# A change to a kernel

A Trainium2 kernel in raw Bass. Each change is traced through the code before it is run; then its result is given, and at the end why.

## The inputs

From the reference program:

~~~python
kernel_name = 'mk_seq_preln_d2_jaxref_r8_4417a1'
~~~

The reference program's inputs, by name, type and shape:

~~~text
L0_attn_x: float32 [2, 1024, 128]
L0_attn_ln1_g: float32 [2, 128]
L0_attn_ln1_b: float32 [2, 128]
L0_attn_ln2_g: float32 [2, 128]
L0_attn_ln2_b: float32 [2, 128]
L0_attn_wq: float32 [2, 128, 128]
L0_attn_bq: float32 [2, 128]
L0_attn_wk: float32 [2, 128, 128]
L0_attn_bk: float32 [2, 128]
L0_attn_wv: float32 [2, 128, 128]
L0_attn_bv: float32 [2, 128]
L0_attn_wo: float32 [2, 128, 128]
L0_attn_w1: float32 [2, 128, 512]
L0_attn_b1: float32 [2, 512]
L0_attn_w2: float32 [2, 512, 128]
L0_ffn_wqkv: float32 [2, 128, 1536]
L0_ffn_q_scale: float32 [2, 64]
L0_ffn_k_scale: float32 [2, 64]
L0_ffn_wo: float32 [2, 512, 128]
L0_ffn_ln_g: float32 [2, 128]
L0_ffn_ln_b: float32 [2, 128]
L0_ffn_w1: float32 [2, 128, 682]
L0_ffn_b1: float32 [2, 682]
L0_ffn_w2: float32 [2, 341, 128]
L0_ffn_b2: float32 [2, 128]
L1_attn_qkv_w: float32 [128, 384]
L1_attn_qkv_b: float32 [384]
L1_attn_rq_w: float32 [128, 32]
L1_attn_rq_b: float32 [32]
L1_attn_rkv_w: float32 [128, 64]
L1_attn_rkv_b: float32 [64]
L1_attn_rout_w: float32 [32, 128]
L1_attn_rout_b: float32 [128]
L1_attn_out_w: float32 [128, 128]
L1_attn_out_b: float32 [128]
L1_attn_gl_w: float32 [8, 1]
L1_attn_gr_w: float32 [8, 1]
L1_ffn_Wr: float32 [128, 64]
L1_ffn_br: float32 [64]
L1_ffn_Wup: float32 [64, 128, 32]
L1_ffn_bup: float32 [64, 32]
L1_ffn_Wgate: float32 [64, 128, 32]
L1_ffn_bgate: float32 [64, 32]
L1_ffn_Wdown: float32 [64, 32, 128]
L1_ffn_bdown: float32 [64, 128]
~~~

## The kernel

This version passes the check below. Parts that the changes do not touch are left out, as marked.

~~~python
from collections import namedtuple
from contextlib import ExitStack
import numpy as np
import concourse.bass as bass
from concourse import mybir
P = 128
T = 2048
SEQ = 1024
NB = T // SEQ
NT = T // P
TPS = SEQ // P
CH = 512
NCH = T // CH
# ... lines 14 to 20 left out
E = 64
# ... lines 22 to 31 left out
U16 = mybir.dt.uint16
# ... lines 33 to 36 left out
def build(nc, a, out):
    ctx = ExitStack()
    with ctx, nc.allow_non_contiguous_dma(reason="biases as columns, one element per partition"):
        uses = {}
        def sb(name, shape, dt=F32, stack=ctx):
            uses[name] = uses.get(name, 0) + 1
            return stack.enter_context(nc.sbuf_tensor(name if uses[name] == 1 else f"{name}_{uses[name]}", shape, dt))
        groups = {}
        def sems(phase, names, stack=ctx):
            if (phase, stack) not in groups:
                groups[phase, stack] = [stack.enter_context(nc.semaphore(f"{phase}_{n}")) for n in names.split()]
            return groups[phase, stack]
        def clear(group):
            nums = sorted(s.num for s in group)
            first = nums[0]
            for n, after in zip(nums, nums[1:] + [None]):
                if after != n + 1:
                    nc.gpsimd.sem_clear(range(first, n + 1))
                    first = after
        def chain(eng, sem, base=0):
# ... lines 57 to 62 left out
        psb = ctx.enter_context(nc.psum_tensor("psb", [P, 8, CH], F32))
        X = sb("X", [P, T])
        H = sb("H", [P, T])
        XL = sb("XL", [P, T])
# ... lines 67 to 69 left out
        warm = sb("warm", [P, 1])
        centre = sb("centre", [P, P])
        centres = [sb(f"centre{i}", [P, P]) for i in range(2)]
        eps = sb("eps", [P, 1])
        bank = [psb[:, i, :] for i in range(8)]
        def cs(c):
            return slice(c * CH, (c + 1) * CH)
        loaded, turned, kept, made = sems("start", "loaded turned kept made")
# ... lines 78 to 81 left out
                def _(sp):
                    sp.dma_start(ident[:], a["c_ident"]).then_inc(loaded, 16)
                    sp.dma_start(xtok[:], a["L0_attn_x"].rearrange("b (n p) d -> p (b n) d", p=P)).then_inc(loaded, 16)
# ... lines 85 to 101 left out
                def _(pe):
                    pe.wait_ge(loaded, 32)
                    for c in range(NCH):
                        for j in range(4):
                            last = pe.transpose(psb[:, c, j * P:(j + 1) * P], xtok[:, 4 * c + j, :], ident[:])
                        last.then_inc(turned, 1)
            clear([loaded, turned, kept, made])
        Stage = namedtuple("Stage", "flags fetch side multiply activate combine")
        def layer_norm(tag, src, dst, gain=None, bias=None, loads=None, shift=False, add=None, shifted=None, then=None):
            g = loaded, moved, centred, squared, held, var_rdy, std_rdy, inv, spread, scaled, normed = sems(
                f"norm{'even' if int(tag[1:]) % 2 == 0 else 'odd'}", "loaded moved centred squared held var_rdy std_rdy inv spread scaled normed")
            with ExitStack() as st:
# ... lines 114 to 116 left out
                with nc.Block() as block:
                    if loads is not None:
                        @block.sync
                        def _(sp):
                            sp.wait_ge(loaded, loads(sp, loaded))
                    if then is not None:
                        @block.sync
                        def _(sp):
                            then.fetch(sp)
                        if then.side is not None:
                            @block.gpsimd
                            def _(pool):
                                then.side(pool)
                    @block.tensor
                    def _(pe):
# ... lines 132 to 146 left out
                        def distribute(c):
                            pe.wait_ge(inv, c // 2 + 1)
                            if c >= 2:
                                pe.wait_ge(scaled, c - 1)
                            for j in range(4):
                                t = 4 * c + j
                                last = pe.matmul(psb[:, 6 + c % 2, j * P:(j + 1) * P], rstd[:, t:t + 1].broadcast_to([P, P]), ident[:], start=True, stop=True)
                            last.then_inc(spread, 1)
                        if add is not None:
# ... lines 156 to 160 left out
                        deviate(2)
                        average(1)
                        deviate(3)
                        average(2)
                        distribute(0)
# ... lines 166 to 172 stand in the diff
                        if shifted is not None:
                            for i in range(6):
                                pe.matmul(psb[:, 0, 0:P], centre[:], ident[:], start=True, stop=True)
                    @block.scalar
                    def _(act):
                        act.activation(warm[:], eps[:, 0:1], ACT.Sqrt)
# ... lines 179 to 181 left out
                        def root(h):
                            act.wait_ge(var_rdy, 2 * h + 2)
                            act.activation(rstd[:, 8 * h:8 * h + 8], psb[:, 4 + h, 0:8], ACT.Sqrt, bias=eps[:, 0:1]).then_inc(std_rdy, 1)
# ... lines 185 to 190 left out
                        def finish(c):
                            act.wait_ge(scaled, c + 1)
                            act.activation(dst[:, cs(c)], dst[:, cs(c)], ACT.Identity, bias=bias).then_inc(normed, 1)
# ... lines 194 to 198 left out
                        if shifted is not None:
                            for c in range(NCH):
                                act.wait_ge(scaled, c + 1)
                                shift_upper(act, dst, shifted, c)
                    if shifted is not None:
                        @block.gpsimd
                        def _(pool):
                            for c in range(NCH):
                                pool.wait_ge(scaled, c + 1)
                                shift_lower(pool, dst, shifted, c)
                    @block.vector
                    def _(dve):
# ... lines 211 to 213 left out
                        def hold(c):
# ... lines 215 to 217 left out
                            else:
                                dve.tensor_scalar(xc[:, cs(c)], bank[c], gain, None, ALU.mult).then_inc(held, 1)
                        def scale(c):
                            dve.wait_ge(spread, c + 1)
                            dve.wait_ge(held, c + 1)
                            dve.tensor_tensor(dst[:, cs(c)], xc[:, cs(c)], psb[:, 6 + c % 2, :], ALU.mult).then_inc(scaled, 1)
# ... lines 224 to 243 left out
            g = summed, added = sems("project", "summed added")
            with nc.Block() as block:
                @block.tensor
                def _(pe):
                    for c in range(NCH):
                        for j, w in enumerate(weights):
                            last = pe.matmul(bank[c], w, sources[j][:, cs(c)], start=(j == 0), stop=(j == len(weights) - 1))
                        last.then_inc(summed, 1)
                @block.vector
                def _(dve):
                    for c in range(NCH):
                        dve.wait_ge(summed, c + 1)
                        dve.tensor_tensor(dst[:, cs(c)], dst[:, cs(c)], bank[c], ALU.add).then_inc(added, 1)
# ... lines 257 to 277 left out
                    def _(sp):
                        sp.wait_ge(loaded, loads(sp, loaded))
                    @block.gpsimd
                    def _(pool):
                        for u in range(NU):
                            p = pr[:, u % NP, :]
                            pool.wait_ge(exped, u + 1)
                            pool.wait_ge(inverted, u + 1)
                            pool.tensor_tensor(p, p, rs[:, u % 2:u % 2 + 1].broadcast_to([P, SEQ]), ALU.mult).then_inc(scaled, 1)
# ... lines 287 to 386 left out
        def window_attention(tag, Q, K, V, VS, masks, prs, pt, scale, weights, dst):
# ... lines 388 to 393 left out
            with ExitStack() as st:
# ... lines 395 to 403 left out
                with nc.Block() as block:
                    @block.gpsimd
                    def _(pool):
                        for n in range(NG):
                            p = prs[n % NP]
                            pool.wait_ge(inverted, n + 1)
                            pool.wait_ge(exped, n + 1)
                            pool.tensor_tensor(p, p, rs[:, n % 2, :].unsqueeze(2).broadcast_to([P, HW, P]), ALU.mult).then_inc(scaled, 1)
                    @block.tensor
                    def _(pe):
                        def scores(n):
# ... lines 415 to 423 left out
                            for k in range(HW // 2):
                                for odd in range(2):
                                    for h in range(2):
# ... lines 427 to 429 left out
                                        last = pe.matmul(psb[64 * odd:64 * odd + 64, 2 * (n % 2) + h, k * P:(k + 1) * P], Q[r, j, q:q + 64],
                                                         K[r, j, o:o + P], start=False, stop=True, tile_position=(64 * h, 64 * odd),
                                                         skip_group_check=True)
# ... lines 433 to 455 left out
                        def project(c):
                            pe.wait_ge(exped, NG - 1 + c // 2)
                            pe.wait_ge(normed, 4 * c + 4)
                            for j, w in enumerate(weights):
                                last = pe.matmul(bank[c], w, Q[:, j, cs(c)], start=(j == 0), stop=(j == len(weights) - 1), skip_group_check=True)
                            last.then_inc(summed, 1)
# ... lines 462 to 499 left out
                        def add(c):
                            dve.wait_ge(summed, c + 1)
                            dve.tensor_tensor(dst[:, cs(c)], dst[:, cs(c)], bank[c], ALU.add).then_inc(added, 1)
# ... lines 503 to 633 left out
        def local_attention(tag, K, QM, VM, MT, masks, minus, ident2, halves, scale, result, bias, acc):
# ... lines 635 to 638 left out
            with ExitStack() as st:
# ... lines 640 to 646 left out
                with nc.Block() as block:
# ... lines 648 to 664 left out
                    def _(pe):
# ... lines 666 to 691 left out
                        def mix(k):
# ... lines 693 to 696 left out
                            for u in range(2):
                                h = 2 * half + u
                                for c in range(2):
                                    for j in range(4):
                                        r = slice(64 * c, 64 * c + 64)
                                        last = pe.matmul(vview(n, c)[32 * j:32 * j + 32, half, :], VM[r, n, h * P + 32 * j:h * P + 32 * j + 32],
                                                         pt[r, k % NP, j, u, :], start=(h == 0), stop=(h == 3), tile_position=(64 * c, 32 * j),
                                                         skip_group_check=True)
# ... lines 705 to 713 left out
                    def _(act):
                        for k in range(NG):
                            for side in range(2):
                                two = slice(2 * side, 2 * side + 2)
                                act.wait_ge(scored, 2 * k + side + 1)
                                if k >= NP:
                                    act.wait_ge(mixed, k - NP + 1)
                                act.activation(pt[:, k % NP, two, :, :], sview[:, two, :, :], ACT.Exp, scale=scale).then_inc(exped, 1)
                    @block.vector
                    def _(dve):
                        def add(n):
                            dve.wait_ge(mixed, 2 * n + 2)
                            for c in range(2):
                                w = BROAD if (n + 1) % TPS else P - 64 * c
                                x = acc[:, :, n * P + 64 * c:n * P + 64 * c + w]
                                if c:
                                    dve.wait_ge(added, 2 * n + 1)
                                dve.tensor_tensor(x, x, vview(n, c)[:, :, 0:w], ALU.add).then_inc(added, 1)
                        def norm(n):
                            own, total = (both[:, n % 2, i, :] for i in range(2))
# ... lines 734 to 752 left out
        fst = ctx.enter_context(ExitStack())
# ... lines 754 to 804 left out
        HEADS, DH = 2, 64
        with ExitStack() as st:
# ... lines 807 to 830 left out
            for l in range(LAYERS):
                with ExitStack() as sa:
# ... lines 833 to 841 left out
                    with ExitStack() as sc:
                        qf = sb("A_qf", [P, 2, CH], stack=sc)
                        kf = sb("A_kf", [P, 2, CH], stack=sc)
                        def fetch(sp):
                            sp.wait_ge(loaded, issue(sp, loaded, ffn_weights(l)))
                        def multiply(pe, ready, distribute):
# ... lines 848 to 863 left out
                        def combine(dve, scale):
# ... lines 865 to 886 left out
                        def side(pool):
# ... lines 888 to 891 left out
                        def activate(act, finish):
# ... lines 893 to 906 left out
                        layer_norm("n1", H, XL, g1[:, 0:1], b1n[:, 0:1],
                                   then=Stage(g, fetch, side, multiply, activate, combine))
# ... lines 909 to 912 left out
                g = loaded, hid_rdy, sloped, sig_rdy, hid_out, sum_rdy, added, tabled = sems("A4", "loaded hid_rdy sloped sig_rdy hid_out sum_rdy added tabled", st)
                with ExitStack() as sa:
                    sg = sb("A_sg", [P, 2, CH], stack=sa)
                    hb = sb("A_hb", [P, 2, CH], stack=sa)
                    def fetch(sp):
                        if l + 1 < LAYERS:
                            sp.wait_ge(loaded, issue(sp, loaded, attention_weights(l + 1)))
                    def side(pool):
                        rope_tables(pool, tabled)
                    def multiply(pe, ready, distribute):
# ... lines 923 to 927 left out
                        for u in range(4 * NCH):
                            c, j = divmod(u, 4)
                            if j == 0:
                                pe.wait_ge(ready, c + 1)
                            if u >= 4:
                                pe.wait_ge(hid_out, u - 3)
                            pe.matmul(bank[u % 4], w1[:, j * P:(j + 1) * P], XL[:, cs(c)], start=True, stop=True).then_inc(hid_rdy, 1)
# ... lines 935 to 939 left out
                    def activate(act, finish):
# ... lines 941 to 943 left out
                        for u in range(4 * NCH):
# ... lines 945 to 947 left out
                            act.activation(sg[:, u % 2, :], bank[u % 4], ACT.Sigmoid, bias=bhs[:, u % 4:u % 4 + 1],
                                           scale=1.702).then_inc(sig_rdy, 1)
                            if u < 3:
                                finish(1 + u)
                    def combine(dve, scale):
                        dve.tensor_scalar(bhs[:], bh[:], 1.702, None, ALU.mult).then_inc(sloped, 1)
                        def add(c):
                            dve.wait_ge(sum_rdy, 4 * c + 4)
                            dve.tensor_tensor(H[:, cs(c)], H[:, cs(c)], bank[4 + c], ALU.add).then_inc(added, 1)
                        scale(2)
                        for u in range(4 * NCH):
                            if u == 1:
                                scale(3)
# ... lines 961 to 964 left out
                                                     in1=sg[:, u % 2, :], op0=ALU.add, op1=ALU.mult).then_inc(hid_out, 1)
                            if u >= 5 and u % 4 == 1:
                                add(u // 4 - 1)
                        add(NCH - 1)
                    layer_norm("n2", H, XL, g2[:, 0:1], b2n[:, 0:1],
# ... lines 970 to 975 stand in the diff
                with ExitStack() as sa:
                    QT = sb("F_Q", [P, 4, T], stack=sa)
                    KT = sb("F_K", [P, 4, P + T], stack=sa)
                    V = sb("F_V", [P, NT, HEADS, DH], stack=sa)
                    VS = sb("F_VS", [P, NT, HEADS, DH], stack=sa)
                    g = (loaded, zeroed, staged, made, squared, v_kept, summed, rooted, inv, roped, unit, turned, q_kept, k_kept,
                         dstep, v_moved) = sems("F1", "loaded zeroed staged made squared v_kept summed rooted inv roped unit "
                                                "turned q_kept k_kept dstep v_moved", st)
                    with ExitStack() as sc, nc.Block() as block:
                        hs = XL
# ... lines 986 to 993 left out
                        def _(sp, l=l):
                            issue(sp, loaded, hidden_weights(l))
                            for n in range(NT):
                                sp.wait_ge(v_kept, n + 1)
                                if n + 1 < NT:
                                    sp.dma_start(VS[0:HALF, n + 1, :, :], V[HALF:P, n, :, :]).then_inc(v_moved, 16)
                                sp.dma_start(VS[HALF:P, n, :, :], V[0:HALF, n, :, :]).then_inc(v_moved, 16)
                            sp.wait_ge(loaded, 16 * (6 + 2 * len(FFN_BLOCKS)))
                            sp.wait_ge(v_moved, 16 * (2 * NT - 1))
                        @block.gpsimd
                        def _(pool):
# ... lines 1005 to 1007 left out
                            pool.memset(VS[0:HALF, 0, :, :], 0.0).then_inc(zeroed, 1)
                            def finish(n, o, first):
# ... lines 1010 to 1013 left out
                                pool.tensor_tensor(rs[:, o, :].rearrange("p (h d) -> p h d", d=DH), rs[:, o, :].rearrange("p (h d) -> p h d", d=DH),
                                                   rn[:, o, :].unsqueeze(2).broadcast_to([P, 2 * HEADS, DH]), ALU.mult).then_inc(unit, 1)
# ... lines 1016 to 1080 left out
                        def _(act):
                            def stage(n, o):
                                act.activation(hst[:, o, :], hs[:, ds(n * P, P)], ACT.Copy).then_inc(staged, 1)
                            def tile(n, o, first, last):
# ... lines 1085 to 1088 left out
                                act.activation(V[:, ds(n, 1), :, :].rearrange("p o h d -> p (o h d)"), bank[4], ACT.Copy).then_inc(v_kept, 1)
# ... lines 1090 to 1093 left out
                            def keep(n):
                                act.wait_ge(turned, n + 1)
                                act.activation(QT[:, :, ds(n * P, P)], bank[5].rearrange("p (j n) -> p j n", n=P), ACT.Copy).then_inc(q_kept, 1)
                                act.activation(KT[:, :, ds(P + n * P, P)], bank[6].rearrange("p (j n) -> p j n", n=P), ACT.Copy).then_inc(k_kept, 1)
                            act.activation(warm[:], eps[:, 0:1], ACT.Sqrt)
                            act.wait_ge(zeroed, 1)
# ... lines 1100 to 1113 left out
                    clear(g)
                    window_attention("F2", QT, KT, V, VS, mask, [u.rearrange("p (w n) -> p w n", n=P) for u in (XL[:, 0:2 * CH], XL[:, 2 * CH:T])]
                                     + [raw[:, o, :, :].rearrange("p s (w n) -> p (s w) n", n=P) for o in range(2)],
                                     tab[:, :, :, :].rearrange("p o s (w n) -> p o (s w) n", n=P), 8.0,
                                     [F_wo[:, j, :] for j in range(4)], H)
# ... lines 1119 to 1124 stand in the diff
                    NJ = len(FFN_BLOCKS)
                    NU = NCH * NJ
                    def fetch(sp):
                        if more:
                            issue(sp, drawn, table_parts(l + 1))
                            sp.wait_ge(loaded, issue(sp, loaded, window_weights(l + 1)))
                    def side(pool):
                        pool.wait_ge(drawn, 16 * 3)
                        rope_tables(pool, tabled)
                        pool.wait_ge(tabled, 1)
# ... lines 1135 to 1140 stand in the diff
                            m = FFN_BLOCKS[j][1]
                            pe.wait_ge(hid_out, u + 1)
                            pe.matmul(bank[4 + c], F_w2[0:m, j, :], hb[0:m, u % 2, :], start=(j == 0), stop=(j == NJ - 1)).then_inc(sum_rdy, 1)
                        for u in range(NU):
                            c, j = divmod(u, NJ)
                            o, m = FFN_BLOCKS[j]
                            if j == 0:
                                pe.wait_ge(ready, c + 1)
                            if u >= 2:
                                pe.wait_ge(hid_out, u - 1)
                            pe.matmul(psb[0:m, 2 * (u % 2), :], F_w1[:, FFN_HID + o:FFN_HID + o + m], XL[:, cs(c)], start=True, stop=True).then_inc(g_rdy, 1)
                            pe.matmul(psb[0:m, 2 * (u % 2) + 1, :], F_w1[:, o:o + m], XL[:, cs(c)], start=True, stop=True).then_inc(a_rdy, 1)
                            if u in (0, 1):
                                distribute(2 + u)
# ... lines 1155 to 1157 left out
                        if more:
                            for _ in range(10):
                                pe.matmul(psb[:, 0, 0:P], centre[:], ident[:], start=True, stop=True)
                    def activate(act, finish):
                        act.activation(warm[:], eps[:, 0:1], ACT.Gelu)
                        finish(0)
                        for u in range(NU):
# ... lines 1165 to 1169 left out
                            act.activation(gl[0:m, u % 2, :], psb[0:m, 2 * (u % 2), :], ACT.Gelu, bias=bag[0:m, 3 + j:4 + j]).then_inc(gelu_rdy, 1)
# ... lines 1171 to 1175 left out
                        if more:
                            act.wait_ge(added, NCH)
                            shift_upper(act, H, XL, NCH - 1)
                    def combine(dve, scale):
                        def add(c):
                            dve.wait_ge(sum_rdy, NJ * c + NJ)
                            dve.scalar_tensor_tensor(out=H[:, cs(c)], in0=bank[4 + c], scalar=bo[:, 0:1], in1=H[:, cs(c)],
                                                     op0=ALU.add, op1=ALU.add).then_inc(added, 1)
                            if more and c % 2 == 0:
                                dve.memset(XL[P // 2:P, c * CH:c * CH + 1], 0.0)
                        scale(2)
                        for u in range(NU):
                            j = u % NJ
                            m = FFN_BLOCKS[j][1]
                            if u == 1:
                                scale(3)
                            dve.wait_ge(gelu_rdy, u + 1)
                            dve.wait_ge(a_rdy, u + 1)
                            if u >= 2:
                                dve.wait_ge(sum_rdy, u - 1)
                            dve.scalar_tensor_tensor(out=hb[0:m, u % 2, :], in0=psb[0:m, 2 * (u % 2) + 1, :], scalar=bag[0:m, j:j + 1],
                                                     in1=gl[0:m, u % 2, :], op0=ALU.add, op1=ALU.mult).then_inc(hid_out, 1)
                            if u > NJ and u % NJ == 1:
# ... lines 1199 to 1206 stand in the diff
        with ExitStack() as st:
            wqkv = sb("G_wqkv", [P, 3 * P], stack=st)
            wrq = sb("G_wrq", [P, LD], stack=st)
            wrkv = sb("G_wrkv", [P, 2 * LD], stack=st)
            wrout = sb("G_wrout", [P, P], stack=st)
            wout = sb("G_wout", [P, P], stack=st)
            bqkv = sb("G_bqkv", [P, 3], stack=st)
            brq = sb("G_brq", [P, 1], stack=st)
            brkv = sb("G_brkv", [P, 2], stack=st)
            brout, bout, gl, gr = (sb(f"G_c{n}", [P, 1], stack=st) for n in range(4))
            rows = sb("G_rows", [P, 8], stack=st)
# ... lines 1218 to 1227 stand in the diff
                         (brout[:], a["L1_attn_rout_b"].rearrange("(p o) -> p o", o=1)),
                         (bout[:], a["L1_attn_out_b"].rearrange("(p o) -> p o", o=1))]
                for c in range(NCH):
                    r = slice(LD * c, LD * c + LD)
                    parts += [(wrout[r, :], a["L1_attn_rout_w"]), (brq[r, :], a["L1_attn_rq_b"].rearrange("(p o) -> p o", o=1)),
                              (brkv[r, :], a["L1_attn_rkv_b"].rearrange("(j p) -> p j", p=LD))]
# ... lines 1234 to 1319 stand in the diff
            g = (loaded, pooled, rq_rdy, proj, rq_out, keyed, valued, scored, maxed, split, turned, moved, rescored, exped, mixed,
                 inverted, normed, emptied) = sems(
                "G3", "loaded pooled rq_rdy proj rq_out keyed valued scored maxed split turned moved rescored exped mixed "
                "inverted normed emptied", st)
            with ExitStack() as sa, nc.Block() as block:
                lbits = sb("G_lbits", [P, P + TPS * 2 * LAT + 2 * P], BF16, stack=sa)
                own = sb("G_lown", [P, 2, LD], stack=sa)
                pool_t = sb("G_pool", [P, NB, 2, LAT], stack=sa)
                rq = sb("G_rq", [P, CH], stack=sa)
                rk = sb("G_rk", [P, NB * LAT], stack=sa)
                rkz = sb("G_rkz", [P, NB, LH, LAT], stack=sa)
                rvz = sb("G_rvz", [P, NB, 2, LD], stack=sa)
# ... lines 1332 to 1334 left out
                mt = sb("G_lmt", [P, CH], BF16, stack=sa)
                pr = sb("G_lpr", [P, 2, T], stack=sa)
                inv = sb("G_linv", [P, CH], stack=sa)
# ... lines 1338 to 1341 left out
                def _(sp):
                    sp.dma_start(lbits[:].bitcast(U16), a["c_lbits"]).then_inc(loaded, 16)
                    sp.dma_start(own[:], a["c_lown"].rearrange("p (o n) -> p o n", o=2)).then_inc(loaded, 16)
                @block.gpsimd
                def _(pool):
                    pool.memset(parts[:], 0.0).then_inc(emptied, 1)
                @block.vector
                def _(dve):
# ... lines 1350 to 1355 left out
                    dve.tensor_scalar(rk[:], psb[:, 5, 0:NB * LAT], brkv[:, 0:1], None, ALU.add).then_inc(keyed, 1)
                    dve.wait_ge(keyed, 1)
                    dve.tensor_tensor(rkz[:, :, :, :], rk[:, :].rearrange("p (b l) -> p b l", b=NB).unsqueeze(2).broadcast_to([P, NB, LH, LAT]),
                                      rows[:, 0:LH].unsqueeze(1).unsqueeze(3).broadcast_to([P, NB, LH, LAT]), ALU.mult).then_inc(keyed, 1)
                    dve.wait_ge(loaded, 32)
                    dve.wait_ge(proj, 2)
                    dve.tensor_tensor(rvz[:, :, :, :], psb[:, 6, 0:NB * LD].rearrange("p (b n) -> p b n", b=NB).unsqueeze(2).broadcast_to([P, NB, 2, LD]),
                                      own[:, :, :].unsqueeze(1).broadcast_to([P, NB, 2, LD]), ALU.mult).then_inc(valued, 1)
# ... lines 1364 to 1389 left out
                def _(pe):
# ... lines 1391 to 1441 left out
                    for o in range(2):
                        pe.wait_ge(exped, o + 1)
                        for i in range(2):
                            for c in range(NCH):
                                w = own[:, o, :] if i else rvz[:, c // 2, o, :]
                                last = pe.matmul(psb[lane(c), i, :], w, pr[:, o, cs(c)], start=(o == 0), stop=(o == 1),
                                                 tile_position=(0, LD * c), skip_group_check=True)
                    last.then_inc(mixed, 1)
                @block.scalar
                def _(act):
                    act.wait_ge(rq_rdy, 1)
                    act.activation(rq[:], bank[4], ACT.Identity, bias=brq[:, 0:1]).then_inc(rq_out, 1)
                    for o in range(2):
                        act.wait_ge(rescored, o + 1)
                        act.activation(pr[:, o, :], psb[:, 4 * o:4 * o + 4, :].rearrange("p c n -> p (c n)"), ACT.Exp, scale=DH ** -0.5).then_inc(exped, 1)
            clear(g)
            g = rem_rdy, rem, gate_rdy, gate, diff, prod, mixd, out_rdy, added = sems("G4", "rem_rdy rem gate_rdy gate diff prod mixd out_rdy added", st)
            with ExitStack() as sa, nc.Block() as block:
                R = sb("G_R", [P, T], stack=sa)
                gt = sb("G_gt", [P, T], stack=sa)
                D = sb("G_D", [P, T], stack=sa)
                @block.tensor
                def _(pe):
                    for c in range(NCH):
# ... lines 1466 to 1502 stand in the diff
            wr = sb("M_wr", [P, E], stack=st)
            br = sb("M_br", [P, E], stack=st)
            qi = sb("M_qi", [P, 2, NT], stack=st)
            tri = sb("M_tri", [P, P], stack=st)
# ... lines 1507 to 1520 left out
            def issue(sp, sem, parts):
                for d, s in parts:
                    sp.dma_start(d, s).then_inc(sem, 16)
                return 16 * len(parts)
            layer_norm("n6", X, XL, loads=lambda sp, sem: issue(
                sp, sem, [(wr[:], a["L1_ffn_Wr"]), (br[:], a["L1_ffn_br"].rearrange("(o e) -> o e", o=1).broadcast_to([P, E])),
# ... lines 1527 to 1531 left out
            g = (loaded, load0, load1, load2, up_rdy, gate_rdy, silu, gated, built, logit, soft, shifted, exped, scored, turned, lower, upper, kept,
                 compared, ended, summed, spread, less, tied, counted, rstep, folded, chosen, split, based) = sems(
# ... lines 1534 to 1563 left out
            with ExitStack() as sa, nc.Block() as block:
# ... lines 1565 to 1582 left out
                def _(sp):
                    issue(sp, load[2], up_weights(2, 2))
                    issue(sp, loaded, [(bd[:], a["L1_ffn_bdown"])] + down_weights(0, 0) + down_weights(1, 1))
                    for b in range(3, EBLK):
                        sp.wait_ge(gated, (b - 2) * NCH)
                        issue(sp, load[b % 3], up_weights(b, b % 3))
                    sp.wait_ge(loaded, 16 * 5)
                @block.tensor
                def _(pe):
# ... lines 1592 to 1626 left out
                    for m in range(NT):
                        pe.wait_ge(less, m + 1)
                        for n in range(m + 1, NT):
                            pe.matmul(psb[:, 3, n:n + 1], less_b[:, m % 2, n * P:(n + 1) * P], onesb[:], start=(m == 0 and n == 1), stop=False,
                                      skip_group_check=True)
                        pe.wait_ge(tied, m + 1)
                        pe.matmul(psb[:, 3, m:m + 1], tied_b[:, m % 2, :], onesb[:], start=False, stop=(m == NT - 1),
                                  skip_group_check=True).then_inc(counted, 1)
# ... lines 1635 to 1684 left out
                def _(pool):
# ... lines 1686 to 1690 left out
                    for r in range(2):
                        rows = slice(r * E, (r + 1) * E)
# ... lines 1693 to 1811 left out
                def _(pool):
                    pool.memset(every[:], 1.0).then_inc(built, 1)
                @block.sync
                def _(sp):
                    with sp.Fori(1, PAIRS) as i:
                        for o in range(2):
                            sp.wait_ge(down_n, (2 * i + o - 1) * NCH)
                            issue(sp, load[o], down_weights(2 * i + o, o))
# ... lines 1820 to 1899 left out
            def _(pe):
                for c in range(NCH):
                    for j in range(4):
                        n = 4 * c + j
                        last = pe.transpose(psb[:, c, j * P:(j + 1) * P], X[:, n * P:(n + 1) * P], ident[:])
                    last.then_inc(turned, 1)
            @block.vector
            def _(dve):
                for c in range(NCH):
                    dve.wait_ge(turned, c + 1)
                    dve.tensor_copy(xtok[:, 4 * c:4 * c + 4, :], bank[c].rearrange("p (j n) -> p j n", n=P)).then_inc(kept, 1)
            @block.sync
            def _(sp):
                o = out.rearrange("b (n p) d -> p (b n) d", p=P)
                for c in range(NCH):
                    sp.wait_ge(kept, c + 1)
                    sp.dma_start(o[:, 4 * c:4 * c + 4, :], xtok[:, 4 * c:4 * c + 4, :]).then_inc(stored, 16)
                sp.wait_ge(stored, 16 * NCH)
def constants():
# ... lines 1919 to 1948 left out
    own = (x >= i) & (x < P + i)
    row = np.arange(P)[:, None]
    parts = [np.where(own[:, ends], f(0), f(NEG))]
# ... lines 1952 to 1959 left out
    parts = [((np.arange(P)[None, :] // POOL == g) & (g < 8)).astype(f)]
# ... lines 1961 to 1994 left out
~~~

## The check

Each version is built for the chip and then run in the instruction-level simulator with its race detector on. The run must end, and the outputs must be finite and agree with the reference within bounds. A version can fail by a data race, a semaphore race, a deadlock, NaN or inf, wrong values, a read of memory that it has not written, or a refusal by the build. The simulator fills memory that was never written with NaN and refuses most reads of bytes that still belong to an earlier tile.

## Change 1, to the kernel above

~~~diff
--- before.py
+++ after.py
@@ -166,7 +166,7 @@
                         average(3)
                         distribute(1)
                         if then is not None:
-                            then.multiply(pe, normed, distribute)
+                            then.multiply(pe, scaled if gain is None else normed, distribute)
                         else:
                             distribute(2)
                             distribute(3)
@@ -970,6 +970,8 @@
                                then=Stage(g, fetch, side if l + 1 == LAYERS else None, multiply, activate, combine))
         HEADS, DH = 8, 64
         HD = HEADS * DH
+        GH = 8
+        gst = ctx.enter_context(ExitStack())
         with ExitStack() as st:
             layer_norm("n3", X, H, add=H, shifted=XL)
             for l in range(LAYERS):
@@ -1119,6 +1121,9 @@
                 g = loaded, drawn, a_rdy, g_rdy, gelu_rdy, hid_out, sum_rdy, added, tabled = sems(
                     "F4", "loaded drawn a_rdy g_rdy gelu_rdy hid_out sum_rdy added tabled", st)
                 more = l + 1 < LAYERS
+                if not more:
+                    VM = sb("G_V", [P, NT, 4 * (P + GH)], stack=gst)
+                    MT = sb("G_MT", [P, NB, SEQ + P], BF16, stack=gst)
                 with ExitStack() as sa:
                     gl = sb("F_gl", [P, 2, CH], stack=sa)
                     hb = sb("F_hb", [P, 2, CH], stack=sa)
@@ -1135,6 +1140,14 @@
                         for c in range(NCH):
                             pool.wait_ge(added, c + 1)
                             shift_lower(pool, H, XL, c)
+                    def clean(pool):
+                        for c in range(NCH):
+                            pool.memset(VM[:, 4 * c:4 * c + 4, :], 0.0).then_inc(tabled, 1)
+                        pool.wait_ge(tabled, NCH)
+                        for h in range(4):
+                            e = (h + 2) % 4
+                            pool.memset(VM[:, :, h * P:(h + 1) * P].rearrange("p n (q d) -> p n q d", q=4)[:, :, :, e * GH:(e + 1) * GH], 1.0)
+                        pool.memset(MT[:, :, SEQ:SEQ + P], 0.0)
                     def multiply(pe, ready, distribute):
                         def down(u):
                             c, j = divmod(u, NJ)
@@ -1199,8 +1212,7 @@
                                 add(u // NJ - 1)
                         add(NCH - 1)
                     layer_norm("n4", H, XL, lg[:, 0:1], lb[:, 0:1], shift=True,
-                               then=Stage(g, fetch, side if more else None, multiply, activate, combine))
-        fst.close()
+                               then=Stage(g, fetch, side if more else clean, multiply, activate, combine))
         HEADS, DH = 16, 8
         LH = 4
         LD = LH * DH
@@ -1218,10 +1230,9 @@
             same = sb("G_same", [P, P], stack=st)
             GL = sb("G_GL", [P, P], stack=st)
             GR = sb("G_GR", [P, P], stack=st)
-            LT = sb("G_LT", [P, T], stack=st)
-            acc = sb("G_acc", [P, 2, T], stack=st)
+            LT = H
             LO = sb("G_LO4", [P, CH], stack=st)
-            def loads(sp, sem):
+            def weights():
                 parts = [(wqkv[:], a["L1_attn_qkv_w"]), (wrq[:], a["L1_attn_rq_w"]), (wrkv[:], a["L1_attn_rkv_w"]),
                          (wout[:], a["L1_attn_out_w"]), (rows[:], a["c_rows"]), (same[:], a["c_same"]),
                          (bqkv[:], a["L1_attn_qkv_b"].rearrange("(j p) -> p j", p=P)),
@@ -1234,86 +1245,77 @@
                 for t, n in ((gl, "gl_w"), (gr, "gr_w")):
                     for h in range(HEADS):
                         parts.append((t[h * DH:(h + 1) * DH, :], a[f"L1_attn_{n}"]))
-                for d, s in parts:
-                    sp.dma_start(d, s).then_inc(sem, 16)
-                return 16 * len(parts)
-            layer_norm("n5", X, XL, loads=loads, add=H)
+                return parts
             with ExitStack() as sa:
-                QN = sb("G_Q", [P, T], stack=sa)
                 KN = sb("G_KN", [P, T], stack=sa)
                 QM = sb("G_QM", [P, 4, T + P], stack=sa)
-                KM = sb("G_K", [P, 4, NB, P + SEQ], stack=sa)
-                VM = sb("G_V", [P, NT, 4 * (P + DH)], stack=sa)
-                MT = sb("G_MT", [P, NB, SEQ + P], BF16, stack=sa)
                 bits = sb("G_bits", [P, 64 + 4 * WIDE + 256 + 256 + 128], BF16, stack=sa)
-                g = loaded, qk_rdy, q_out, k_out, v_rdy, v_out, zeroed, masked = sems(
-                    "G1", "loaded qk_rdy q_out k_out v_rdy v_out zeroed masked", st)
-                with nc.Block() as block:
-                    @block.sync
-                    def _(sp):
-                        sp.dma_start(bits[:].bitcast(U16), a["c_bits"]).then_inc(loaded, 16)
-                        sp.wait_ge(loaded, 16)
-                    @block.tensor
-                    def _(pe):
-                        for c in range(NCH):
-                            o = 4 * (c % 2)
-                            for i, out_ in enumerate((q_out, k_out)):
-                                if c >= 2:
-                                    pe.wait_ge(out_, c - 1)
-                                pe.matmul(bank[o + i], wqkv[:, i * P:(i + 1) * P], XL[:, cs(c)], start=True, stop=True).then_inc(qk_rdy, 1)
+                sk = sa.enter_context(ExitStack())
+                QN = sb("G_Q", [P, T], stack=sk)
+                KM = sb("G_K", [P, 4, NB, P + SEQ], stack=sk)
+                g = loaded, qk_rdy, q_out, k_out, v_rdy, v_out, masked = sems("G1", "loaded qk_rdy q_out k_out v_rdy v_out masked", st)
+                parts = weights() + [(bits[:].bitcast(U16), a["c_bits"])]
+                LOADED = 16 * len(parts)
+                def fetch(sp):
+                    for d, s in parts:
+                        sp.dma_start(d, s).then_inc(loaded, 16)
+                    sp.wait_ge(loaded, LOADED)
+                def multiply(pe, ready, distribute):
+                    pe.wait_ge(loaded, LOADED)
+                    for c in range(NCH):
+                        o = 3 * (c % 2)
+                        pe.wait_ge(ready, c + 1)
+                        for i, out_ in enumerate((q_out, k_out)):
                             if c >= 2:
-                                pe.wait_ge(v_out, 4 * (c - 1))
-                            for j in range(4):
-                                last = pe.matmul(psb[:, o + 3, j * P:(j + 1) * P], XL[:, (4 * c + j) * P:(4 * c + j + 1) * P],
-                                                 wqkv[:, 2 * P:3 * P], start=True, stop=True)
-                            last.then_inc(v_rdy, 1)
-                    @block.vector
-                    def _(dve):
-                        for c in range(NCH):
-                            b, x = divmod(c * CH, SEQ)
-                            dve.wait_ge(k_out, c + 1)
-                            for h in range(4):
-                                dve.tensor_scalar(KM[:, h, b, P + x:P + x + CH], KN[:, cs(c)], rows[:, h:h + 1], None, ALU.mult)
-                            for h in range(2, 4):
-                                last = dve.tensor_scalar(QM[:, h, cs(c)], QN[:, cs(c)], rows[:, h:h + 1], None, ALU.mult)
-                            last.then_inc(masked, 1)
+                                pe.wait_ge(out_, c - 1)
+                            pe.matmul(bank[o + i], wqkv[:, i * P:(i + 1) * P], XL[:, cs(c)], start=True, stop=True).then_inc(qk_rdy, 1)
                             if c == 0:
-                                dve.tensor_scalar(GL[:], same[:], gl[:, 0:1], None, ALU.mult)
-                                dve.tensor_scalar(GR[:], same[:], gr[:, 0:1], None, ALU.mult)
-                    @block.gpsimd
-                    def _(pool):
-                        for c in range(NCH):
-                            pool.memset(VM[:, 4 * c:4 * c + 4, :], 0.0).then_inc(zeroed, 1)
-                        for c in range(NCH):
-                            pool.wait_ge(q_out, c + 1)
-                            pool.tensor_tensor(QM[:, 0:2, cs(c)], QN[:, cs(c)].unsqueeze(1).broadcast_to([P, 2, CH]),
-                                               rows[:, 0:2].unsqueeze(2).broadcast_to([P, 2, CH]), ALU.mult)
-                        pool.wait_ge(zeroed, NCH)
+                                distribute(2 + i)
+                        if c >= 2:
+                            pe.wait_ge(v_out, 4 * (c - 1))
+                        for j in range(4):
+                            last = pe.matmul(psb[:, o + 2, j * P:(j + 1) * P], XL[:, (4 * c + j) * P:(4 * c + j + 1) * P],
+                                             wqkv[:, 2 * P:3 * P], start=True, stop=True)
+                        last.then_inc(v_rdy, 1)
+                def combine(dve, scale):
+                    scale(2)
+                    scale(3)
+                    dve.memset(KM[:, :, :, 0:P], 0.0)
+                    dve.memset(QM[:, :, T:T + P], 0.0)
+                    dve.wait_ge(loaded, LOADED)
+                    for c in range(NCH):
+                        b, x = divmod(c * CH, SEQ)
+                        dve.wait_ge(q_out, c + 1)
+                        for h in range(1, 4):
+                            dve.tensor_scalar(QM[:, h, cs(c)], QN[:, cs(c)], rows[:, h:h + 1], None, ALU.mult)
+                        dve.wait_ge(k_out, c + 1)
                         for h in range(4):
-                            e = (h + 2) % 4
-                            pool.memset(VM[:, :, h * P:(h + 1) * P].rearrange("p n (q d) -> p n q d", q=4)[:, :, :, e * DH:(e + 1) * DH], 1.0)
-                        pool.memset(KM[:, :, :, 0:P], 0.0)
-                        pool.memset(QM[:, :, T:T + P], 0.0)
-                        pool.memset(MT[:, :, SEQ:SEQ + P], 0.0)
-                    @block.scalar
-                    def _(act):
-                        for c in range(NCH):
-                            o = 4 * (c % 2)
-                            act.wait_ge(qk_rdy, 2 * c + 1)
-                            act.activation(QN[:, cs(c)], bank[o], ACT.Identity, bias=bqkv[:, 0:1]).then_inc(q_out, 1)
-                            act.wait_ge(qk_rdy, 2 * c + 2)
-                            act.activation(KN[:, cs(c)], bank[o + 1], ACT.Identity, bias=bqkv[:, 1:2]).then_inc(k_out, 1)
-                            act.wait_ge(v_rdy, c + 1)
-                            act.wait_ge(zeroed, c + 1)
-                            for j in range(4):
-                                own = VM[:, 4 * c + j, :].rearrange("p (h n) -> p h n", h=4)[:, :, 0:P].rearrange("p h (q n) -> p h q n", q=4)[:, :, :, 0:DH]
-                                act.activation(own, psb[:, o + 3, j * P:(j + 1) * P].rearrange("p (q h d) -> p h q d", q=4, h=4), ACT.Copy).then_inc(v_out, 1)
-                clear(g)
+                            last = dve.tensor_scalar(KM[:, h, b, P + x:P + x + CH], KN[:, cs(c)], rows[:, h:h + 1], None, ALU.mult)
+                        last.then_inc(masked, 1)
+                    dve.tensor_scalar(GL[:], same[:], gl[:, 0:1], None, ALU.mult)
+                    dve.tensor_scalar(GR[:], same[:], gr[:, 0:1], None, ALU.mult)
+                def activate(act, finish):
+                    act.wait_ge(loaded, LOADED)
+                    for c in range(NCH):
+                        o = 3 * (c % 2)
+                        act.wait_ge(qk_rdy, 2 * c + 1)
+                        act.activation(QN[:, cs(c)], bank[o], ACT.Identity, bias=bqkv[:, 0:1]).then_inc(q_out, 1)
+                        act.wait_ge(qk_rdy, 2 * c + 2)
+                        act.activation(KN[:, cs(c)], bank[o + 1], ACT.Identity, bias=bqkv[:, 1:2]).then_inc(k_out, 1)
+                        act.wait_ge(v_rdy, c + 1)
+                        for j in range(4):
+                            own = VM[:, 4 * c + j, :].rearrange("p (h n) -> p h n", h=4)[:, :, 0:P].rearrange("p h (q n) -> p h q n", q=4)[:, :, :, 0:DH]
+                            act.activation(own, psb[:, o + 2, j * P:(j + 1) * P].rearrange("p (q h d) -> p h q d", q=4, h=4), ACT.Copy).then_inc(v_out, 1)
+                        act.wait_ge(q_out, c + 1)
+                        act.activation(QM[:, 0, cs(c)], QN[:, cs(c)], ACT.Identity, scale=rows[:, 0:1])
+                layer_norm("n5", X, XL, add=H, then=Stage(g, fetch, None, multiply, activate, combine))
                 at = [0, 64, 64 + 4 * WIDE]
                 at += [at[2] + 256, at[2] + 512]
                 local_maxima("G2", QN, KM, bits[:, 0:64].rearrange("p (e n) -> p e n", e=2),
                              lambda v: v.rearrange("p u (e x) -> p u e x", x=32)[:, :, 0:5:4, :],
                              bits[:, at[1]:at[2]].rearrange("p (c x) -> p c x", c=4), MT)
+                sk.close()
+                acc = sb("G_acc", [P, 2, T], stack=sa)
                 ident2 = bits[:, at[4]:at[4] + 128].rearrange("p (e n) -> p e n", e=2)
                 local_attention("G2", KN, QM, VM, MT, bits[:, at[2]:at[3]].rearrange("p (v e n) -> p v e n", v=2, e=2),
                                 bits[:, at[3]:at[4]].rearrange("p (h n) -> p h n", h=4), ident2, rows[:, 4:8], DH ** -0.5, LT, bqkv[:, 2:3], acc[:])
@@ -1466,37 +1468,50 @@
                         r = slice(LD * c, LD * c + LD)
                         pe.matmul(bank[c], wrout[r, :], LO[r, :], start=True, stop=True, tile_position=(LD * c, 0), skip_group_check=True).then_inc(rem_rdy, 1)
                     for c in range(NCH):
-                        pe.wait_ge(rem, c + 1)
-                        pe.matmul(bank[4 + c], GL[:], LT[:, cs(c)], start=True, stop=False)
-                        pe.matmul(bank[4 + c], GR[:], R[:, cs(c)], start=False, stop=True).then_inc(gate_rdy, 1)
-                    for c in range(NCH):
+                        pe.matmul(bank[4 + c], GL[:], LT[:, cs(c)], start=True, stop=False, skip_group_check=True)
+                    def project(c):
                         pe.wait_ge(mixd, c + 1)
                         pe.matmul(bank[c], wout[:], D[:, cs(c)], start=True, stop=True).then_inc(out_rdy, 1)
+                    for c in range(NCH):
+                        pe.wait_ge(rem, c + 1)
+                        pe.matmul(bank[4 + c], GR[:], R[:, cs(c)], start=False, stop=True, skip_group_check=True).then_inc(gate_rdy, 1)
+                        if c >= 2:
+                            project(c - 2)
+                    project(2)
+                    project(3)
+                @block.scalar
+                def _(act):
+                    act.activation(warm[:], eps[:, 0:1], ACT.Sigmoid)
+                    for c in range(NCH):
+                        act.wait_ge(rem_rdy, c + 1)
+                        act.activation(R[:, cs(c)], bank[c], ACT.Identity, bias=brout[:, 0:1]).then_inc(rem, 1)
+                    for c in range(NCH):
+                        act.wait_ge(gate_rdy, c + 1)
+                        act.activation(gt[:, cs(c)], bank[4 + c], ACT.Sigmoid).then_inc(gate, 1)
                 @block.vector
                 def _(dve):
                     for c in range(NCH):
                         dve.wait_ge(rem_rdy, c + 1)
-                        dve.tensor_scalar(R[:, cs(c)], bank[c], brout[:, 0:1], None, ALU.add).then_inc(rem, 1)
-                    dve.wait_ge(rem, NCH)
-                    for c in range(NCH):
-                        dve.tensor_tensor(D[:, cs(c)], LT[:, cs(c)], R[:, cs(c)], ALU.subtract).then_inc(diff, 1)
-                    dve.wait_ge(diff, NCH)
-                    for c in range(NCH):
-                        dve.wait_ge(gate, c + 1)
-                        dve.tensor_tensor(D[:, cs(c)], D[:, cs(c)], gt[:, cs(c)], ALU.mult).then_inc(prod, 1)
-                    for c in range(NCH):
-                        dve.wait_ge(prod, c + 1)
-                        dve.tensor_tensor(D[:, cs(c)], D[:, cs(c)], R[:, cs(c)], ALU.add).then_inc(mixd, 1)
-                    for c in range(NCH):
+                        dve.scalar_tensor_tensor(out=D[:, cs(c)], in0=LT[:, cs(c)], scalar=brout[:, 0:1], in1=bank[c],
+                                                 op0=ALU.subtract, op1=ALU.subtract).then_inc(diff, 1)
+                    def add(c):
                         dve.wait_ge(out_rdy, c + 1)
                         dve.scalar_tensor_tensor(out=X[:, cs(c)], in0=bank[c], scalar=bout[:, 0:1], in1=X[:, cs(c)],
                                                  op0=ALU.add, op1=ALU.add).then_inc(added, 1)
-                @block.scalar
-                def _(act):
                     for c in range(NCH):
-                        act.wait_ge(gate_rdy, c + 1)
-                        act.activation(gt[:, cs(c)], bank[4 + c], ACT.Sigmoid).then_inc(gate, 1)
+                        dve.wait_ge(diff, c + 1)
+                        dve.wait_ge(gate, c + 1)
+                        dve.tensor_tensor(D[:, cs(c)], D[:, cs(c)], gt[:, cs(c)], ALU.mult).then_inc(prod, 1)
+                        dve.wait_ge(prod, c + 1)
+                        dve.wait_ge(rem, c + 1)
+                        dve.tensor_tensor(D[:, cs(c)], D[:, cs(c)], R[:, cs(c)], ALU.add).then_inc(mixd, 1)
+                        if c >= 2:
+                            add(c - 2)
+                    add(2)
+                    add(3)
             clear(g)
+        gst.close()
+        fst.close()
         BIG = 3e38
         PAIRS = EBLK // 2
         with ExitStack() as st:
~~~

### Trace

1. Inventory, in diff order.
- `then.multiply` receives `scaled` when `gain is None`, else `normed`.
- `GH = 8` and a stack `gst` appear. `VM` and `MT` go into `gst` when `not more`.
- `clean(pool)` fills `VM` and the tail of `MT` during the n4 block, counting on `tabled`. n4 takes `clean` as side on the last layer, and `fst.close()` moves down.
- `LT = H`. `acc` moves into `sa` after `sk.close()`. `loads` becomes `weights()`.
- The n5 norm and the G1 block merge into one Stage. PSUM banks are 0-2 and 3-5 for G1 and 6-7 for `spread`. Semaphore `zeroed` goes.
- G4: `R` is made on ScalarE and `D` directly from `bank[c]`. GL matmuls come first, and project/add are interleaved.
- `gst.close()` and `fst.close()` come before the M phase.

2. Ready semaphore. n1, n2 and n4 pass a gain, so they still get `normed`. n5 has neither gain nor bias, and its `activate` never calls `finish`. Would `normed` stay at 0? It would, and `scaled` is chosen instead. `scale(c)` increments it on the write of `dst[:, cs(c)]`, which is XL, the operand the G1 matmuls read.

3. PE order in n5. After `distribute(0)` and `distribute(1)`, PE waits `loaded >= LOADED`, then for c=0 `scaled >= 1`, and writes bank 0. `distribute(2)` waits `inv >= 2` and `scaled >= 1` and writes bank 6. Bank 1 follows, then `distribute(3)` waits `scaled >= 2`, then V goes to bank 2. c=1 waits `scaled >= 2` and uses banks 3, 4, 5. c=2 waits `scaled >= 3`, `q_out >= 1`, `k_out >= 1`, `v_out >= 4`. c=3 waits 4, 2, 2, 8.
Can this hang? DVE's `combine` starts with `scale(2)`, `scale(3)`, needing spread 3 and 4, both issued inside PE trip c=0. `scale(0)` and `scale(1)` need only `distribute(0)` and `distribute(1)`. No cycle.

4. Do those matmuls overwrite norm data? Bank 0 holds deviations for chunk 0. `scale(0)` waits `held >= 1`, so `scaled >= 1` covers its hold. Banks 4 and 5 hold variances read by `root(h)`. `inv >= 2`, awaited in `distribute(2)`, follows both roots, and none of PE's G1 matmuls touches these banks before trip c=1. Bank 1 is written after `inv >= 2`, bank 2 after `scaled >= 2`, bank 3 also after `scaled >= 2`. The DVE order of `hold(1..3)` against `scale` and `inv` is in left-out lines. The variance needs every chunk squared, so the squaring reads are covered by `inv >= 2`. The hold order for banks 1 to 3 stays undecided by print. How `add=H` combines with a Stage is also left out.

5. ScalarE in n5. It waits `loaded`, then reads bank o into QN, bank o+1 into KN, and bank o+2 four times into VM. c=0 uses 0, 1, 2; c=1 uses 3, 4, 5; c=3 again 3, 4, 5. PE reuse of o=0 at c=2 waits q_out 1, k_out 1, v_out 4, exactly the c=0 increments. The write `QM[:, 0, cs(c)]` reads QN after `act.wait_ge(q_out, c + 1)`, which the same-engine rule calls for.

6. DVE in n5. `rows`, `same` and `gl` are read after `dve.wait_ge(loaded, LOADED)`. QM heads 1-3 come here and head 0 on ScalarE, so all four are written once. KM heads 0-3 write `P + x` upward; the memset covers 0:P, disjoint. `QM[:, :, T:T + P]` is filled too. The removed Pool fills of KM and QM are thereby replaced. GL and GR are finished before the block ends.

7. VM and MT. `clean` zeroes VM in four memsets, each incrementing `tabled`, waits 4, then writes ones. Does anybody else count on `tabled` there? In F4 only `side` does, and it is passed only if `more`. So 4 is exact. Is the unit region disjoint from the data? Ones sit at `128h + 32q + 8e`, e=(h+2)%4; data at `136h + 32q`, i.e. slot h of each 32. e never equals h, and the largest data end is 408+96+8 = 512, inside 544. The ScalarE writes come in a later block, so the lost `zeroed` waits are covered. `GH` equals the later `DH` = 8, so the shape is the same as before.

8. Loads. `fetch` issues `weights()` plus bits, all on one semaphore, and every consumer waits the full 16*len(parts). The Trainium skill says intermediate DMA counts prove nothing; no intermediate count is used. SP also waits the total, so a later clear is not early.

9. Lifetimes. H is read by n5 as `add` and written as LT by `local_attention`, a later block; n6 takes X alone. QN and KM serve `local_maxima` and are closed before `acc`; `local_attention` takes KN, QM, VM, MT. VM is entered in `gst` while the F phase's `st` is open and outlives it. Out-of-order release is builder behaviour with no printed line. VM is 16*544*4 = 34816 bytes and MT 4608, now alive in F4, and `fst` stays through G, while LT (8192) goes and acc (16384) no longer overlaps KM (36864). The contents of `fst` are left out, so the total cannot be formed.

10. G4 arithmetic. `(LT - brout) - bank[c]` equals LT - R. ScalarE writes R = bank + brout. DVE forms D*gt + R after waits on `diff`, `gate`, `prod`, `rem`. Correct.

11. G4 PE reuse. `project(c)` overwrites bank c after `mixd >= c+1`. `mixd` follows `rem >= c+1` (ScalarE read) and `diff` (DVE read), so both readers are done. GL starts banks 4-7, GR adds with `start=False`; projects use banks 0-3, so no start clears those bits between.

12. G4 cycle check. DVE trip 2 needs gate 3, from PE trip 2's GR, issued before `project(0)`. Then `add(0)` needs out_rdy 1; PE `project(0)` needs mixd 1, already given. PE trip 3 gives gate_rdy 4, then `project(1)` with mixd 2. DVE trip 3 then `add(1)`, and the tail 2, 3. It ends.

13. Shared reading in G4: both ScalarE and DVE wait `rem_rdy >= c+1` and read `bank[c]`. Nothing orders them. The Trainium skill's PSUM page says reads against reads in one bank and quadrant also collide on the chip. The values are not written meanwhile, so no data race in the usual sense exists; whether the simulator's detector reports two reads is not shown.

14. Weighing. No certain fault was found. The riskiest new access is PE's write of banks 0-5 inside the norm, closed by `ready` = `scaled` together with `inv >= 2` for what is printed. The residual risks are the read-read pair in G4, the out-of-order stack, and unseen space. The forecast is that the version passes.

Verdict before the run: it passes the check (chance of passing: 70 in 100).

### Result

The version failed with a data race.

~~~text
PsumBankConflict: PSUM bank conflict (core 0): Activation READ(psb) and the earlier DVE READ(psb) both use PSUM bank 0, partitions 0-31, and nothing orders them: the earlier instruction is DVE instruction #1089 and engine Activation is only synchronized with DVE instructions through #1088.
Prior Instruction I-13797 : DVE TensorScalarPtr wait:S[G4_rem_rdy]>=1 out=[dt.float32@G_D_set:[[2048, 128], [1, 512]]] in=[dt.float32@H_set:[[2048, 128], [1, 512]], dt.float32@G_c0_set:[[1, 128], [1, 1]], dt.float32@psb_set:[[4096, 128], [1, 512]]] op0=AluOpType.subtract reverse0=False op1=AluOpType.subtract reverse1=False apply_transpose=False is_tensor_scalar_addr=False is_scalar_tensor_tensor=True is_tensor_tensor_scan=False negate_second_output=False  update:S[G4_diff]++1
Current Instruction I-13779 : ACT Activation wait:S[G4_rem_rdy]>=1 out=[dt.float32@G_R_set:[[2048, 128], [1, 512]]] in=[dt.float32@psb_set:[[4096, 128], [1, 512]], dt.float32@G_c0_set:[[1, 128], [1, 1]], 1, 0] func=ActivationFunctionType.Identity  update:S[G4_rem]++1
~~~

## Trying a fix

Step 13 found it: in G4, DVE I-13797 (#1089) and Activation I-13779 both wait only for `G4_rem_rdy` >= 1 and read PSUM bank 0. A repair must order each pair; `rem` already counts the ScalarE reads, so DVE can wait for it.

~~~diff
--- before.py
+++ after.py
@@ -1493,4 +1493,5 @@
                     for c in range(NCH):
                         dve.wait_ge(rem_rdy, c + 1)
+                        dve.wait_ge(rem, c + 1)
                         dve.scalar_tensor_tensor(out=D[:, cs(c)], in0=LT[:, cs(c)], scalar=brout[:, 0:1], in1=bank[c],
                                                  op0=ALU.subtract, op1=ALU.subtract).then_inc(diff, 1)
~~~

`rem` reaches c + 1 only when the ScalarE read of `bank[c]` is complete, so DVE reads after it in all four trips. ScalarE needs only `rem_rdy` for this, which PE raises before waiting on anything from DVE, so no cycle forms. No count or space changes. `project(c)` still follows both reads through `mixd`. The remaining risk is a wrong value or a later fault that the stopped run hid. Chance of passing: 88 in 100.

The patched version passed the check.

The pass confirms that the added `rem` wait orders the two reads, with no hidden fault in the check; the version was not run on a chip. The patch cures the fault. It gives up the overlap of the two reads of one bank, and VectorE can no longer read a bank ahead of ScalarE; ScalarE may still read the next bank while VectorE reads this one. The kept `rem_rdy` wait and the later `rem` wait in VectorE's stream are now redundant.

## Why change 1 failed

The deciding rule comes from the message, and the Trainium skill's PSUM page agrees: two engines may not access one bank and quadrant at once, reads against reads included. Before the change `bank[c]` had one reader: VectorE took `R` from it, then built `D` from `R` in SBUF.

A chip is exposed too, though no chip run is shown. That page reports overlapping ScalarE and VectorE reads raising `PSUM_COLLISION` on trn2, with mostly wrong data. The values being equal and unwritten protects nothing.

The trace in hindsight. Step 13 named the right pair and cited the page that calls read-read a collision. It then set the pair aside: "no data race in the usual sense exists", and left open whether the detector reports two reads. That leaned on the memory-race rule, under which two reads are harmless, although the page it cited counts them as a collision. The two printed waits at c=0, both on `rem_rdy` 1, already decided the case.

Step 14 repeats the error with "No certain fault was found": it lists the pair only as a residual risk and ranks PE's writes in the norm as riskiest.

Step 11 is right that both readers finish before `project(c)`, but it orders them only against PE, not against each other. Step 10's "Correct" covers arithmetic alone. Step 9 says that QN and KM serve `local_maxima` and are closed before `acc`. The diff passes QN and KM to `local_maxima`, and those two sit in `sk`. KN sits in `sa` and stays live for `local_attention`. Step 9's two doubts, the out-of-order stack and the space total, did not stop the patched version.

To carry over. When a change moves one result to another engine and leaves a second engine reading the same PSUM bank, check that something orders the two reads wherever they share a 32-partition quadrant, such as a semaphore from one reader to the other or a chain of waits through another engine. A shared wait on the producing matmul does not order them, and two reads already conflict.
